# A change to a kernel

A Trainium2 kernel in Tile for eight cores. Each change is traced through the code before it is run; then its result is given, and at the end why.

## The inputs

From the reference program:

~~~python
kernel_name = 'mk_cond_seq_d2_seqx_r4_335717'
~~~

The reference program's inputs, by name, type and shape, before any split over the cores:

~~~text
x: bfloat16 [4, 512, 256]
cond_2048: bfloat16 [4, 512]
mask_BxSx1_fk1: bfloat16 [4, 512, 1]
mask_BxS_ff1: bfloat16 [4, 512]
L0_cond_ln_w: bfloat16 [256]
L0_cond_ln_b: bfloat16 [256]
L0_cond_Wq: bfloat16 [256, 256]
L0_cond_bq: bfloat16 [256]
L0_cond_Wk: bfloat16 [256, 256]
L0_cond_bk: bfloat16 [256]
L0_cond_Wv: bfloat16 [256, 256]
L0_cond_bv: bfloat16 [256]
L0_cond_W_emb: bfloat16 [512, 512]
L0_cond_b_emb: bfloat16 [512]
L0_cond_ln2_w: bfloat16 [256]
L0_cond_ln2_b: bfloat16 [256]
L0_cond_W_out: bfloat16 [256, 256]
L0_cond_b_out: bfloat16 [256]
L1_cond_norm_w: bfloat16 [256]
L1_cond_norm_b: bfloat16 [256]
L1_cond_q_w: bfloat16 [256, 256]
L1_cond_q_b: bfloat16 [256]
L1_cond_k_w: bfloat16 [256, 256]
L1_cond_k_b: bfloat16 [256]
L1_cond_v_w: bfloat16 [256, 256]
L1_cond_v_b: bfloat16 [256]
L1_cond_emb_w: bfloat16 [512, 512]
L1_cond_emb_b: bfloat16 [512]
L1_cond_sb_norm_w: bfloat16 [256]
L1_cond_sb_norm_b: bfloat16 [256]
L1_cond_out_w: bfloat16 [256, 256]
L1_cond_out_b: bfloat16 [256]
~~~

## The kernel

This version passes the check below.

~~~python
import concourse.bass as bass
from concourse import mybir
from concourse.libnrt import CoreAddress, get_dma_mask_from_physical
from concourse.replica_groups import logical_to_physical_core_id
BF = mybir.dt.bfloat16
F32 = mybir.dt.float32
ACTF = mybir.ActivationFunctionType
ALU = mybir.AluOpType
AX = mybir.AxisListType
PAIR = ("core_a", "core_b")
SHIFT = 40.0
RLO, RHI = 1e-30, 1e20
def input_shard_spec():
    return {
        "x": (PAIR, "hbm", None),
        "cond_2048": (PAIR, None),
        "mask_BxSx1_fk1": (PAIR, "hbm", None),
        "mask_BxS_ff1": (PAIR, "hbm"),
    }
def _phys(arm, rank):
    return logical_to_physical_core_id(arm.logical - arm.logical % 8 + rank, arm.node_id_4)
def _route(arm, rank):
    dst = _phys(arm, rank)
    a = CoreAddress.from_physical(dst)
    mask = get_dma_mask_from_physical(_phys(arm, arm.logical % 8), dst)
    return dict(pid=a.pnc, routing_id=a.rid, dma_engine_mask=mask)
def _to_rank0_total(arm):
    dst = _phys(arm, 0)
    return sum(bin(get_dma_mask_from_physical(_phys(arm, r), dst)).count("1") for r in range(8))
def kernel(tc, ins, outs):
    with tc.sbuf_pool(name="sb", bufs=1) as sb, tc.psum_pool(name="ps", bufs=1) as psp:
        _body(tc, ins, outs[0], sb, psp)
def _body(tc, ins, out, sb, psp):
    nc = tc.nc
    V, S, G, T = nc.vector, nc.scalar, nc.gpsimd, nc.tensor
    ET = mybir.EngineType
    count = [0]
    def sbt(shape, dt, name):
        return sb.tile(shape, dt, name=name, tag=name)
    def ps(bank, shape, dt=F32):
        count[0] += 1
        n = f"p{count[0]}"
        return psp.tile(shape, dt, name=n, tag=n, offset=bank * 2048)
    eb = sbt([128, 2, 4], F32, "eb")
    ap_ = sbt([128, 2, 128], BF, "ap")
    kp = sbt([128, 2, 2, 256], BF, "kp")
    ve = sbt([128, 4, 16, 17], BF, "ve")
    all0 = sbt([128, 8, 256], BF, "all0")
    all1 = sbt([128, 8, 256], BF, "all1")
    def col(name, n=2):
        t = sbt([128, n], BF, "c_" + name)
        nc.sync.dma_start(out=t[:], in_=ins[name].rearrange("(c p) -> p c", p=128))
        return t
    def row(name, n=256):
        t = sbt([128, n], BF, "r_" + name)
        nc.sync.dma_start(out=t[:], in_=ins[name].rearrange("(o n) -> o n", o=1).broadcast_to([128, n]))
        return t
    def wt(name, k=2, n=256):
        t = sbt([128, k, n], BF, "w_" + name)
        nc.sync.dma_start(out=t[:], in_=ins[name].rearrange("(c p) n -> p c n", p=128))
        return t
    x = sbt([128, 2, 256], BF, "x")
    nc.sync.dma_start(out=x[:], in_=ins["x"][0].rearrange("(t p) d -> p t d", p=128))
    lnw0 = col("L0_cond_ln_w")
    lnb0 = col("L0_cond_ln_b")
    cnd = sbt([128, 4], BF, "cnd")
    nc.sync.dma_start(out=cnd[:], in_=ins["cond_2048"][0].rearrange("(c p) -> p c", p=128))
    m0 = ins["mask_BxSx1_fk1"][0].rearrange("t o -> (t o)")
    mkb = sbt([128, 256], BF, "mkb")
    nc.sync.dma_start(out=mkb[:], in_=m0.rearrange("(o n) -> o n", o=1).broadcast_to([128, 256]))
    wk0 = wt("L0_cond_Wk")
    wq0 = wt("L0_cond_Wq")
    bq0 = row("L0_cond_bq")
    wv0 = wt("L0_cond_Wv")
    bv0 = row("L0_cond_bv")
    mkc0 = sbt([128, 2], BF, "mkc0")
    nc.sync.dma_start(out=mkc0[:], in_=m0.rearrange("(t p) -> p t", p=128))
    wemb0 = wt("L0_cond_W_emb", 4, 512)
    bemb0 = col("L0_cond_b_emb", 4)
    bout0 = row("L0_cond_b_out")
    ln2w0 = col("L0_cond_ln2_w")
    ln2b0 = col("L0_cond_ln2_b")
    wout0 = wt("L0_cond_W_out")
    lnw1 = col("L1_cond_norm_w")
    lnb1 = col("L1_cond_norm_b")
    wk1 = wt("L1_cond_k_w")
    wq1 = wt("L1_cond_q_w")
    qb1 = col("L1_cond_q_b")
    wv1 = wt("L1_cond_v_w")
    bv1 = row("L1_cond_v_b")
    mkc1 = sbt([128, 2], BF, "mkc1")
    nc.sync.dma_start(out=mkc1[:], in_=ins["mask_BxS_ff1"][0].rearrange("(t p) -> p t", p=128))
    wemb1 = wt("L1_cond_emb_w", 4, 512)
    bemb1 = row("L1_cond_emb_b", 512)
    ln2w1 = row("L1_cond_sb_norm_w")
    ln2b1 = row("L1_cond_sb_norm_b")
    bout1 = row("L1_cond_out_b")
    wout1 = wt("L1_cond_out_w")
    ident = sbt([128, 128], BF, "ident")
    G.memset(ident[:], 0.0)
    G.affine_select(out=ident[:], in_=ident[:], compare_op=ALU.not_equal, fill=1.0, base=0,
                    pattern=[[-1, 128]], channel_multiplier=1)
    zero = sbt([128, 512], BF, "zero")
    V.memset(zero[:], 0.0)
    ones = sbt([128, 128], BF, "ones")
    V.memset(ones[:], 1.0)
    mhalf = sbt([128, 1], F32, "mhalf")
    V.memset(mhalf[:], -0.5)
    bdm = sbt([128, 128], F32, "bdm")
    V.memset(bdm[:], 0.0)
    ind = sbt([128, 4], BF, "ind")
    V.memset(ind[:], 0.0)
    for j in range(4):
        V.memset(bdm[32 * j:32 * j + 32, 32 * j:32 * j + 32], 1.0)
        V.memset(ind[32 * j:32 * j + 32, j:j + 1], 1.0)
    par = sbt([128, 2], F32, "par")
    for i in range(2):
        V.tensor_reduce(par[:, i:i + 1], ident[:].rearrange("p (a b c) -> p a b c", a=4, b=2)[:, :, i, :],
                        AX.XY, ALU.add)
    cc_cm = tc.collective(replica_groups=[list(range(8))],
                          shared_outs=[eb[:, 1, :], ap_[:], kp[:, 1], ve[:, 2:4], all0[:], all1[:]], sems=6)
    cc = cc_cm.__enter__()
    def exchange(dst, src, sem):
        for arm in tc.SwitchCoreId([ET.Pool], n=128):
            cc.remote_dma(dst, src, remote_sem=cc.sems[sem], **_route(arm, (arm.logical % 8) ^ 1))
        cc.wait_inc(cc.sems[sem], 16, acquire=[dst])
    def warm(bank, k, n=512):
        d = ps(bank, [128, 512])
        for _ in range(k):
            T.matmul(d[:, 0:n], zero[:, 0:128], zero[:, 0:n], start=True, stop=True)
    def tof(eng, c, n, name):
        t = sbt([128, n], F32, name)
        if eng is S:
            S.copy(t[:], c)
        else:
            eng.tensor_copy(t[:], c)
        return t
    class Stats:
        def __init__(self, src, name, pr=slice(0, 128)):
            self.src, self.pr = src, pr
            self.st = sbt([128, 6], F32, name + "st")
            self.mv = sbt([128, 2], F32, name + "mv")
            self.rs = sbt([128, 1], F32, name + "rs")
        def bn(self):
            V.bn_stats(self.st[self.pr], self.src)
            return self
        def aggr(self):
            V.bn_aggr(self.mv[self.pr], self.st[self.pr])
            return self
        def rstd(self):
            V.tensor_scalar(self.mv[self.pr, 1:2], self.mv[self.pr, 1:2], 1e-5, None, ALU.add)
            G.tensor_tensor(self.rs[self.pr], self.mv[self.pr, 1:2], mhalf[self.pr], ALU.pow)
            return self
        def __getitem__(self, i):
            return (self.mv, self.rs)[i][self.pr]
    def stats(src, name):
        return Stats(src, name).bn().aggr().rstd()
    def norm(dst, src, ms):
        V.tensor_scalar(dst, src, ms[0][:, 0:1], ms[1], ALU.subtract, ALU.mult)
    with tc.manual_schedule(engines={ET.PE, ET.Activation, ET.DVE, ET.Pool}):
        warm(7, 9)
        lw0 = tof(S, lnw0[:], 2, "lw0")
        lb0 = tof(S, lnb0[:], 2, "lb0")
        cth = sbt([128, 4], F32, "cth")
        sc = sbt([128, 4], BF, "sc")
        scb = sbt([128, 4, 128], BF, "scb")
        S.activation(cth[:], cnd[:], ACTF.Tanh, scale=0.5)
        mbb = sbt([128, 256], F32, "mbb")
        S.activation(mbb[:], mkb[:], ACTF.Copy, bias=-1e6, scale=1e6)
        def ln_T(srcs, w, b, dst, nm, filler):
            h = sbt([128, 2, 256], BF, nm + "h")
            ms = [stats(srcs[t], f"{nm}{t}") for t in range(2)]
            p = [[ps(2 * t + d, [128, 128], BF) for d in range(2)] for t in range(2)]
            for t in range(2):
                norm(h[:, t, :], srcs[t], ms[t])
                for d in range(2):
                    T.transpose(p[t][d][:], h[:, t, d * 128:(d + 1) * 128], ident[:])
                filler(t)
            for t in range(2):
                tk = slice(t * 128, (t + 1) * 128)
                V.tensor_scalar(dst[:, 0, tk], p[t][0][:], w[:, 0:1], b[:, 0:1], ALU.mult, ALU.add)
                S.activation(dst[:, 1, tk], p[t][1][:], ACTF.Identity, bias=b[:, 1:2], scale=w[:, 1:2])
        x0 = sbt([128, 2, 256], BF, "x0")
        ln_T([x[:, 0, :], x[:, 1, :]], lw0, lb0, x0, "l0", lambda t: warm(7, 1))
        def proj_tok(p, w, xs, t, brow):
            T.matmul(p, ident[:], brow[:], start=True, stop=False)
            for d in range(2):
                T.matmul(p, xs[:, d, t * 128:(t + 1) * 128], w[:, d, :], start=False, stop=d == 1)
        G.tensor_scalar(cth[:], cth[:], 1.0, 0.5, ALU.add, ALU.mult)
        G.tensor_tensor(sc[:], cth[:], cnd[:], ALU.mult)
        mk0 = tof(G, mkc0[:], 2, "mk0")
        G.tensor_copy(scb[:], sc[:].unsqueeze(2).broadcast_to([128, 4, 128]))
        pkT = [ps(4 + c, [128, 256]) for c in range(2)]
        for t in range(2):
            for c in range(2):
                for d in range(2):
                    T.matmul(pkT[c][:, t * 128:(t + 1) * 128], wk0[:, d, c * 128:(c + 1) * 128],
                             x0[:, d, t * 128:(t + 1) * 128], start=d == 0, stop=d == 1)
        pq = [ps(6 + t, [128, 256]) for t in range(2)]
        pv = [ps(t, [128, 256]) for t in range(2)]
        for t in range(2):
            proj_tok(pq[t][:], wq0, x0, t, bq0)
        for t in range(2):
            proj_tok(pv[t][:], wv0, x0, t, bv0)
        kT = sbt([128, 2, 256], F32, "kT")
        kmx = sbt([128, 2], F32, "kmx")
        ekT = sbt([128, 2, 256], BF, "ekT")
        for c in range(2):
            V.tensor_tensor_reduce(kT[:, c, :], pkT[c][:], mbb[:], 1.0, -3e38, ALU.add, ALU.max, kmx[:, c:c + 1])
            V.tensor_scalar(eb[:, 0, c:c + 1], kmx[:, c:c + 1], -1.0, None, ALU.mult)
            S.activation(ekT[:, c, :], kT[:, c, :], ACTF.Exp, bias=eb[:, 0, c:c + 1], scale=1.0,
                         accum_out=eb[:, 0, 2 + c:3 + c])
        exchange(eb[:, 1, :], eb[:, 0, :], 0)
        qmx = sbt([128, 2, 8], F32, "qmx")
        qs = sbt([128, 2, 8, 32], F32, "qs")
        qe = sbt([128, 2, 256], BF, "qe")
        def qsub(t):
            pqt = pq[t][:].rearrange("p (h d) -> p h d", d=32)
            V.tensor_reduce(qmx[:, t, :], pqt, AX.X, ALU.max)
            V.tensor_tensor(qs[:, t], pqt, qmx[:, t, :].unsqueeze(2).broadcast_to([128, 8, 32]), ALU.subtract)
        pke = [ps(2 + c, [128, 2, 128], BF) for c in range(2)]
        ke = sbt([128, 2, 2, 128], BF, "ke")
        vv = sbt([128, 2, 256], BF, "vv")
        for c in range(2):
            for t in range(2):
                T.transpose(pke[c][:, t, :], ekT[:, c, t * 128:(t + 1) * 128], ident[:])
        qsub(0)
        S.activation(vv[:, 0, :], pv[0][:], ACTF.Copy, scale=mk0[:, 0:1])
        V.tensor_copy(ke[:, 0], pke[0][:])
        S.copy(ke[:, 1], pke[1][:])
        S.activation(vv[:, 1, :], pv[1][:], ACTF.Copy, scale=mk0[:, 1:2])
        qsub(1)
        pc0 = ps(5, [128, 4])
        pa = ps(4, [128, 2, 128])
        for g in range(2):
            for t in range(2):
                T.matmul(pa[:, g, :], ke[:, g, t, :], vv[:, t, g * 128:(g + 1) * 128], start=t == 0, stop=t == 1)
        for t in range(2):
            S.activation(qe[:, t, :], qs[:, t].rearrange("p h d -> p (h d)"), ACTF.Exp)
        ff = sbt([128, 2, 2], F32, "ff")
        tot = sbt([128, 2], F32, "tot")
        fs = sbt([128, 2, 2], F32, "fs")
        V.tensor_tensor(tot[:], eb[:, 0, 0:2], eb[:, 1, 0:2], ALU.min)
        V.tensor_tensor(ff[:], tot[:].unsqueeze(1).broadcast_to([128, 2, 2]), eb[:, :, 0:2], ALU.subtract)
        S.activation(ff[:], ff[:], ACTF.Exp)
        ao = sbt([128, 2, 128], BF, "ao")
        V.tensor_tensor(ao[:], pa[:], bdm[:].unsqueeze(1).broadcast_to([128, 2, 128]), ALU.mult)
        exchange(ap_[:], ao[:], 1)
        for j in range(4):
            for k in range(4):
                T.matmul(pc0[:, j:j + 1], wemb0[:, k, j * 128:(j + 1) * 128], sc[:, k:k + 1], start=k == 0, stop=k == 3)
        pqe = [ps(6 + g, [128, 256], BF) for g in range(2)]
        qeT = sbt([128, 2, 256], BF, "qeT")
        for g in range(2):
            for t in range(2):
                T.transpose(pqe[g][:, t * 128:(t + 1) * 128], qe[:, t, g * 128:(g + 1) * 128], ident[:])
        V.tensor_tensor(fs[:], ff[:], eb[:, :, 2:4], ALU.mult)
        V.tensor_tensor(tot[:], fs[:, 0, :], fs[:, 1, :], ALU.add)
        V.reciprocal(tot[:], tot[:])
        V.tensor_copy(qeT[:, 0, :], pqe[0][:])
        S.copy(qeT[:, 1, :], pqe[1][:])
        V.tensor_tensor(fs[:], ff[:], tot[:].unsqueeze(1).broadcast_to([128, 2, 2]), ALU.mult)
        pqs = ps(2, [128, 2, 2, 4])
        rq = sbt([128, 2, 2, 4], F32, "rq")
        for t in range(2):
            for g in range(2):
                T.matmul(pqs[:, t, g, :], qeT[:, g, t * 128:(t + 1) * 128], ind[:], start=True, stop=True)
        qT = sbt([128, 2, 2, 256], BF, "qT")
        for g in range(2):
            V.tensor_scalar(qT[:, 0, g, :], qeT[:, g, :], fs[:, 0, g:g + 1], None, ALU.mult)
        for g in range(2):
            V.tensor_scalar(qT[:, 1, g, :], qeT[:, g, :], fs[:, 1, g:g + 1], None, ALU.mult)
        V.reciprocal(rq[:], pqs[:])
        def cond_mm(wemb, bemb, bank):
            p = ps(bank, [128, 512])
            T.matmul(p[:], ident[:], bemb[:], start=True, stop=False)
            for k in range(4):
                T.matmul(p[:], scb[:, k, :], wemb[:, k, :], start=False, stop=k == 3)
            return p
        def cond_ab(p, w2, b2, nm):
            e = sbt([128, 512], F32, nm + "e")
            A = sbt([128, 256], F32, nm + "A")
            B = sbt([128, 256], F32, nm + "B")
            S.activation(e[:, 0:256], p[:, 0:256], ACTF.Copy, bias=1.0)
            S.copy(e[:, 256:512], p[:, 256:512])
            G.tensor_tensor(A[:], e[:, 0:256], w2[:], ALU.mult)
            G.tensor_tensor(B[:], e[:, 0:256], b2[:], ALU.mult)
            G.tensor_tensor(B[:], B[:], e[:, 256:512], ALU.add)
            return A, B
        xb = sbt([128, 2, 256], F32, "xb")
        for t in range(2):
            G.tensor_tensor(xb[:, t, :], x[:, t, :], bout0[:], ALU.add)
        e0 = sbt([128, 4], F32, "e0")
        A0 = sbt([128, 2], F32, "A0")
        B0 = sbt([128, 2], F32, "B0")
        V.tensor_tensor(e0[:], pc0[:], bemb0[:], ALU.add)
        G.tensor_scalar(A0[:], e0[:, 0:2], 1.0, None, ALU.add)
        G.tensor_tensor(B0[:], A0[:], ln2b0[:], ALU.mult)
        G.tensor_tensor(A0[:], A0[:], ln2w0[:], ALU.mult)
        G.tensor_tensor(B0[:], B0[:], e0[:, 2:4], ALU.add)
        py = [ps(t, [128, 2, 128]) for t in range(2)]
        for t in range(2):
            T.matmul(py[t][:].rearrange("p g l -> p (g l)"), zero[:, 0:128], zero[:, 0:256], start=True, stop=False,
                     skip_group_check=True)
        for t in range(2):
            for g in range(2):
                T.matmul(py[t][:, g, :], qT[:, 0, g, t * 128:(t + 1) * 128], ao[:, g, :], start=False, stop=False,
                         skip_group_check=True)
        for t in range(2):
            for g in range(2):
                T.matmul(py[t][:, g, :], qT[:, 1, g, t * 128:(t + 1) * 128], ap_[:, g, :], start=False, stop=True,
                         skip_group_check=True)
        class StyleU:
            def __init__(self, y, AB, nm, pr=slice(0, 128)):
                self.y, self.AB, self.pr = y, AB, pr
                self.ms = Stats(y, nm, pr)
                self.za = sbt([128, 256], F32, nm + "za")
                self.u = sbt([128, 256], BF, nm + "u")
            def center(self):
                V.scalar_tensor_tensor(self.za[self.pr], self.y, self.ms[0][:, 0:1], self.AB[0][self.pr],
                                       ALU.subtract, ALU.mult)
                return self
            def finish(self):
                V.scalar_tensor_tensor(self.u[self.pr], self.za[self.pr], self.ms[1], self.AB[1][self.pr],
                                       ALU.mult, ALU.add)
                return self.u
        def style_u(y, AB, nm):
            su = StyleU(y, AB, nm)
            su.ms.bn().aggr().rstd()
            return su.center()
        def style_tr(u, banks):
            pp = [ps(b, [128, 2, 128], BF) for b in banks]
            for p in pp:
                for d in range(2):
                    T.transpose(p[:, d, :], u[:, d * 128:(d + 1) * 128], ident[:])
            return pp
        def style_th(pp, nm):
            th = sbt([128, 2, 128], F32, nm + "t")
            S.activation(th[:], pp[0][:], ACTF.Tanh, scale=0.5)
            return th
        def style_out(pp, th, wout, bank, nm):
            hT = sbt([128, 2, 128], BF, nm + "hT")
            V.scalar_tensor_tensor(hT[:], th[:], 1.0, pp[1][:], ALU.add, ALU.mult)
            po = ps(bank, [128, 256])
            for d in range(2):
                T.matmul(po[:], hT[:, d, :], wout[:, d, :], start=d == 0, stop=d == 1)
            return po
        def residual(dst, po, base):
            V.scalar_tensor_tensor(dst, po[:], 0.5, base, ALU.mult, ALU.add)
        x1 = sbt([128, 2, 256], F32, "x1")
        yn = sbt([128, 2, 256], F32, "yn")
        def y_norm(t):
            V.tensor_tensor(yn[:, t, :].rearrange("p (h l) -> p h l", h=8),
                            py[t][:].rearrange("p g (h l) -> p (g h) l", h=4),
                            rq[:, t].rearrange("p g h -> p (g h)").unsqueeze(2).broadcast_to([128, 8, 32]), ALU.mult)
        zn = sbt([128, 2, 256], BF, "zn")
        h0 = sbt([128, 2, 2, 128], BF, "h0")
        po0 = [ps(4 + 3 * t, [128, 256]) for t in range(2)]
        def z_tail(t, ms):
            norm(zn[:, t, :], yn[:, t, :], ms)
            pz = [ps(b, [128, 128], BF) for b in ((2, 3), (5, 6))[t]]
            for d in range(2):
                T.transpose(pz[d][:], zn[:, t, d * 128:(d + 1) * 128], ident[:])
            for d in range(2):
                S.activation(h0[:, t, d, :], pz[d][:], ACTF.Silu, bias=B0[:, d:d + 1], scale=A0[:, d:d + 1])
            for d in range(2):
                T.matmul(po0[t][:], h0[:, t, d, :], wout0[:, d, :], start=d == 0, stop=d == 1)
        y_norm(0)
        ms0 = Stats(yn[:, 0, :], "s00").bn()
        y_norm(1)
        ms0.aggr().rstd()
        ms1 = Stats(yn[:, 1, :], "s01").bn().aggr().rstd()
        z_tail(0, ms0)
        z_tail(1, ms1)
        po0, po1 = po0
        junk = sbt([128, 1], F32, "junk")
        S.activation(junk[:], mhalf[:], ACTF.Exp)
        pc1 = cond_mm(wemb1, bemb1, 0)
        V.tensor_tensor(x1[:, 0, :], po0[:], xb[:, 0, :], ALU.add)
        lw1 = tof(G, lnw1[:], 2, "lw1")
        lb1 = tof(G, lnb1[:], 2, "lb1")
        mk1 = tof(G, mkc1[:], 2, "mk1")
        qbp = sbt([128, 2, 2], F32, "qbp")
        for c in range(2):
            for i in range(2):
                G.tensor_tensor(qbp[:, c, i:i + 1], qb1[:, c:c + 1], par[:, i:i + 1], ALU.mult)
        G.tensor_copy(ve[:, 0:2, :, 16], mkc1[:].unsqueeze(2).broadcast_to([128, 2, 16]))
        xo = sbt([128, 2, 256], BF, "xo")
        h1 = sbt([128, 2, 256], BF, "h1")
        pt = [[ps(b + d, [128, 128], BF) for d in range(2)] for b in (2, 5)]
        def l1_tr(t):
            for d in range(2):
                T.transpose(pt[t][d][:], h1[:, t, d * 128:(d + 1) * 128], ident[:])
        def l1_ev(t):
            tk = slice(t * 128, (t + 1) * 128)
            V.tensor_scalar(xo[:, 0, tk], pt[t][0][:], lw1[:, 0:1], lb1[:, 0:1], ALU.mult, ALU.add)
            S.activation(xo[:, 1, tk], pt[t][1][:], ACTF.Identity, bias=lb1[:, 1:2], scale=lw1[:, 1:2])
        m0_ = Stats(x1[:, 0, :], "l10").bn()
        V.tensor_tensor(x1[:, 1, :], po1[:], xb[:, 1, :], ALU.add)
        m0_.aggr().rstd()
        m1_ = Stats(x1[:, 1, :], "l11").bn().aggr().rstd()
        AB1 = cond_ab(pc1, ln2w1, ln2b1, "e1")
        norm(h1[:, 0, :], x1[:, 0, :], m0_)
        l1_tr(0)
        norm(h1[:, 1, :], x1[:, 1, :], m1_)
        l1_ev(0)
        l1_tr(1)
        l1_ev(1)
        def proj_T(bank, w, c):
            p = ps(bank, [128, 256])
            for d in range(2):
                T.matmul(p[:], w[:, d, c * 128:(c + 1) * 128], xo[:, d, :], start=d == 0, stop=d == 1)
            return p
        qp = sbt([128, 2, 2, 256], BF, "qp")
        def q_dve(p, c, i):
            V.tensor_scalar(qp[:, c, i, :], p[:], par[:, i:i + 1], qbp[:, c, i:i + 1], ALU.mult, ALU.add)
        def q_act(p, c, i):
            S.activation(qp[:, c, i, :], p[:], ACTF.Identity, bias=qbp[:, c, i:i + 1], scale=par[:, i:i + 1])
        pq0 = proj_T(7, wq1, 0)
        pq0b = proj_T(1, wq1, 0)
        pk0 = proj_T(4, wk1, 0)
        pk1 = proj_T(2, wk1, 1)
        q_dve(pq0, 0, 0)
        q_act(pq0b, 0, 1)
        S.copy(kp[:, 0, 0, :], pk0[:])
        S.copy(kp[:, 0, 1, :], pk1[:])
        exchange(kp[:, 1], kp[:, 0], 2)
        pq1 = proj_T(1, wq1, 1)
        fin = [sbt([128, 256], BF, f"fin{n}") for n in range(2)]
        units = ([(n, 0, 0, g) for n in range(2) for g in range(4)] + [(0, 0, 1, g) for g in range(4)] +
                 [(0, 1, c, g) for c in range(2) for g in range(4)] + [(1, 0, 1, g) for g in range(4)] +
                 [(1, 1, c, g) for c in range(2) for g in range(4)])
        groups = [units[i:i + 3] for i in range(0, 32, 3)]
        yb = [ps(n, [128, 16, 17]) for n in range(2)]
        pend = []
        def qk(i):
            us = groups[i]
            p = ps(5 - 3 * (i % 2), [128, 3, 2, 2, 128])
            P = sb.tile([128, 3, 2, 2, 128], BF, name=f"P{i}", tag="P", bufs=3)
            for mt in range(2):
                for s_, (nt, kh, c, g) in enumerate(us):
                    T.matmul(p[:, s_, mt, :, :], kp[32 * g:32 * g + 32, kh, c, mt * 128:(mt + 1) * 128],
                             qp[32 * g:32 * g + 32, c, :, nt * 128:(nt + 1) * 128], start=True, stop=True,
                             tile_position=(32 * g, 0))
            S.activation(P[:, 0:len(us)], p[:, 0:len(us)], ACTF.Exp, bias=-SHIFT)
            return P
        def av(i, P):
            for s_, (nt, kh, c, g) in enumerate(groups[i]):
                for j in range(2):
                    h = 8 * c + 2 * g + j
                    for mt in range(2):
                        T.matmul(yb[nt][:, h, :], P[:, s_, mt, j, :], ve[:, 2 * kh + mt, h, :], start=False,
                                 stop=kh == 1 and mt == 1, skip_group_check=True)
        def yzero(nt):
            T.matmul(yb[nt][:].rearrange("p h l -> p (h l)"), zero[:, 0:128], zero[:, 0:272], start=True, stop=False,
                     skip_group_check=True)
        xb1 = sbt([128, 2, 256], F32, "xb1")
        y1 = sbt([128, 2, 256], F32, "y1")
        ry = sbt([128, 2, 16], F32, "ry")
        okt = sbt([128, 36], F32, "okt")
        flag = [sbt([1, 1], mybir.dt.int32, f"flag{nt}") for nt in range(2)]
        def range_ok(nt):
            lo = 16 - 16 * nt
            cl = sbt([128, 16], F32, f"cl{nt}")
            okr = sbt([128, 1], F32, f"okr{nt}")
            okb = sbt([128, 1], BF, f"okb{nt}")
            V.tensor_scalar(cl[:], ry[:, nt, :], RLO, RHI, ALU.max, ALU.min)
            if nt == 0:
                mm = sbt([128, 4], F32, "mm")
                V.tensor_tensor(mm[:], ve[:, :, 0, 16], ve[:, :, 0, 16], ALU.mult)
                V.tensor_tensor(okt[:, 32:36], mm[:], ve[:, :, 0, 16], ALU.is_equal)
            V.tensor_tensor(okt[:, lo:lo + 16], cl[:], ry[:, nt, :], ALU.is_equal)
            V.tensor_reduce(okr[:], okt[:, lo:36], AX.X, ALU.min)
            V.tensor_copy(okb[:], okr[:])
            return okb
        def flag_mm(okb, bank):
            pf = ps(bank, [1, 1])
            T.matmul(pf[:], okb[:], ones[:, 0:1], start=True, stop=True)
            return pf
        def set_flag(nt, pf):
            V.tensor_scalar(flag[nt][:], pf[:], 127.5, None, ALU.is_lt)
        def slow_path():
            mb = sbt([128, 4], F32, "mb")
            mh = sbt([128, 2, 4], BF, "mh")
            V.tensor_scalar(mb[:], ve[:, :, 0, 16], 1.0, 1e6, ALU.subtract, ALU.mult)
            V.tensor_copy(mh[:, 0], mb[:])
            V.tensor_tensor(mh[:, 1], mb[:], mh[:, 0], ALU.subtract)
            dg = sbt([128, 2, 4, 128], BF, "dg")
            pm = ps(7, [128, 512])
            for i in range(2):
                V.tensor_tensor(dg[:, i], ident[:].unsqueeze(1).broadcast_to([128, 4, 128]),
                                mh[:, i].unsqueeze(2).broadcast_to([128, 4, 128]), ALU.mult)
                T.matmul(pm[:], ones[:], dg[:, i].rearrange("p m n -> p (m n)"), start=i == 0, stop=i == 1)
            mbs = sbt([128, 512], F32, "mbs")
            V.tensor_copy(mbs[:], pm[:])
            mx = sbt([128, 2, 16], F32, "mx")
            for h in range(16):
                c, g, j = h // 8, h // 2 % 4, h % 2
                for nt in range(2):
                    pS = ps(2 + nt, [128, 512])
                    T.matmul(pS[:], qp[32 * g:32 * g + 32, c, j, nt * 128:(nt + 1) * 128],
                             kp[32 * g:32 * g + 32, :, c, :], start=True, stop=True, tile_position=(32 * g, 0))
                    sS = sb.tile([128, 512], F32, name=f"sS{h}{nt}", tag="sS", bufs=2)
                    V.tensor_tensor_reduce(sS[:], pS[:], mbs[:], 1.0, -3e38, ALU.add, ALU.max, mx[:, nt, h:h + 1])
            V.tensor_scalar(mx[:], mx[:], -1.0, None, ALU.mult)
            mxs = sbt([128, 2, 4, 2, 16], BF, "mxs")
            for b in range(4):
                V.tensor_copy(mxs[:, :, b, 0], mx[:])
                V.tensor_tensor(mxs[:, :, b, 1], mx[:], mxs[:, :, b, 0], ALU.subtract)
            pmt = ps(4, [128, 2, 128], BF)
            for nt in range(2):
                T.transpose(pmt[:, nt, :], mxs[:, nt].rearrange("p b i h -> p (b i h)"), ident[:])
            mT = sbt([128, 256], BF, "mT")
            V.tensor_copy(mT[:], pmt[:].rearrange("p t n -> p (t n)"))
            sel = sbt([128, 16], F32, "sel")
            V.tensor_reduce(sel[:], ident[:].rearrange("p (b h) -> p h b", b=8), AX.X, ALU.add)
            mr = sbt([128, 16, 256], BF, "mr")
            V.tensor_tensor(mr[:], mT[:].unsqueeze(1).broadcast_to([128, 16, 256]),
                            sel[:].unsqueeze(2).broadcast_to([128, 16, 256]), ALU.mult)
            vp = sbt([128, 4, 16, 32], BF, "vp")
            V.memset(vp[:], 0.0)
            V.memset(vp[:, :, :, 16], 1.0)
            V.tensor_copy(vp[:, :, :, 0:16], ve[:, :, :, 0:16])
            yT = sbt([128, 4, 256], BF, "yT")
            pyt = [ps(nt, [128, 4, 4, 32], BF) for nt in range(2)]
            for p in range(8):
                c, g, k = p // 4, p % 4, p % 2
                if k == 0:
                    pY = ps(5 + p // 2 % 2, [128, 512])
                for m in range(4):
                    kh, mt = m // 2, m % 2
                    pT = ps(2 + m % 2, [128, 512])
                    T.matmul(pT[:], kp[32 * g:32 * g + 32, kh, c, mt * 128:(mt + 1) * 128],
                             qp[32 * g:32 * g + 32, c, :, :].rearrange("p j n -> p (j n)"), start=True, stop=False,
                             tile_position=(32 * g, 0))
                    T.matmul(pT[:], ones[32 * g:32 * g + 32, :],
                             mr[32 * g:32 * g + 32, 2 * p:2 * p + 2, :].rearrange("p j n -> p (j n)"),
                             start=False, stop=True, tile_position=(32 * g, 0))
                    pe = sb.tile([128, 512], BF, name=f"pe{p}{m}", tag="pe", bufs=2)
                    S.activation(pe[:], pT[:], ACTF.Exp, bias=mb[:, m:m + 1])
                    T.matmul(pY[64 * k:64 * k + 64, :], vp[:, m, 2 * p:2 * p + 2, :].rearrange("p j l -> p (j l)"), pe[:],
                             start=m == 0, stop=m == 3, tile_position=(0, 64 * k))
                for j in range(2):
                    pr = slice(64 * k + 32 * j, 64 * k + 32 * j + 32)
                    V.tensor_copy(yT[pr, p // 2, :], pY[pr, 256 * j:256 * j + 256])
                if k == 1:
                    for nt in range(2):
                        T.transpose(pyt[nt][:, p // 2].rearrange("p k l -> p (k l)"),
                                    yT[:, p // 2, nt * 128:(nt + 1) * 128], ident[:])
            for nt in range(2):
                yn_ = pyt[nt][:].rearrange("p q k l -> p (q k) l")
                rs = sbt([128, 16], F32, f"slr{nt}")
                V.reciprocal(rs[:], yn_[:, :, 16])
                V.tensor_tensor(y1[:, nt, :].rearrange("p (h l) -> p h l", h=16), yn_[:, :, 0:16],
                                rs[:].unsqueeze(2).broadcast_to([128, 16, 16]), ALU.mult)
                us = style_u(y1[:, nt, :], AB1, f"sl{nt}").finish()
                pp = style_tr(us, (7,)) * 2
                th = style_th(pp, f"sl{nt}")
                po = style_out(pp, th, wout1, 2, f"sl{nt}")
                residual(fin[nt][:], po, xb1[:, nt, :])
        def tail_norm(nt):
            V.reciprocal(ry[:, nt, :], yb[nt][:, :, 16])
            V.tensor_tensor(y1[:, nt, :].rearrange("p (h l) -> p h l", h=16), yb[nt][:, :, 0:16],
                            ry[:, nt, :].unsqueeze(2).broadcast_to([128, 16, 16]), ALU.mult)
            return style_u(y1[:, nt, :], AB1, f"s1{nt}")
        def send(nt, cond):
            dst = (all0, all1)[nt]
            for arm in tc.SwitchCoreId([ET.Pool], n=128):
                with tc.If(cond):
                    cc.rebase()
                    cc.remote_dma(dst[:, arm.logical % 8, :], fin[nt][:], remote_sem=cc.sems[4 + nt], **_route(arm, 0))
        def settle(nt):
            dst = (all0, all1)[nt]
            for arm in tc.SwitchCoreId([ET.Pool], n=128):
                if arm.logical % 8 == 0:
                    cc.wait_inc(cc.sems[4 + nt], _to_rank0_total(arm), acquire=[dst[:]])
        Ps = {0: qk(0), 1: qk(1)}
        for i in range(2):
            q_dve(pq1, 1, i)
        pvb = ps(0, [128, 2, 256])
        pv1 = [pvb[:, t, :] for t in range(2)]
        for t in range(2):
            proj_tok(pv1[t], wv1, xo, t, bv1)
        for t in range(2):
            V.tensor_scalar(ve[:, t, :, 0:16], pv1[t].rearrange("p (h l) -> p h l", h=16), mk1[:, t:t + 1], None,
                            ALU.mult)
        exchange(ve[:, 2:4], ve[:, 0:2], 3)
        last = len(groups) - 1
        done0 = max(i for i, g in enumerate(groups) if any(u[0] == 0 for u in g))
        for i in range(len(groups)):
            if i == done0 + 2:
                u0 = fu.finish()
                pz = style_tr(u0, (0,)) * 2
                th0 = style_th(pz, "s10")
            if i + 2 <= last:
                Ps[i + 2] = qk(i + 2)
            if i == 0:
                yzero(0)
                yzero(1)
            if i == done0 + 3:
                po = style_out(pz, th0, wout1, 0, "s10")
                residual(fin[0][:], po, xb1[:, 0, :])
                set_flag(0, flag_mm(okb0, 0))
                fl0 = nc.values_load(flag[0][:], engines=[ET.Pool], min_val=0, max_val=1)
                send(0, fl0 == 0)
            av(i, Ps.pop(i))
            if i == 2:
                for t in range(2):
                    G.tensor_tensor(xb1[:, t, :], x1[:, t, :], bout1[:], ALU.add)
            if i == done0:
                fu = tail_norm(0)
                okb0 = range_ok(0)
        fu = tail_norm(1)
        u1 = fu.finish()
        okb1 = range_ok(1)
        S.activation(junk[:], mhalf[:], ACTF.Silu)
        warm(2, 5)
        ppt = style_tr(u1, (3,))
        pf1 = flag_mm(okb1, 5)
        hT1 = sbt([128, 2, 128], BF, "hT1")
        S.activation(hT1[:], ppt[0][:], ACTF.Silu)
        set_flag(1, pf1)
        po = ps(4, [128, 256])
        for d in range(2):
            T.matmul(po[:], hT1[:, d, :], wout1[:, d, :], start=d == 0, stop=d == 1)
        V.tensor_tensor(fin[1][:], po[:], xb1[:, 1, :], ALU.add)
        fl1 = nc.values_load(flag[1][:], engines=[ET.Pool], min_val=0, max_val=1)
        send(1, fl1 == 0)
        fl = nc.values_load(flag[1][:], engines=[ET.PE, ET.Activation, ET.DVE, ET.Pool], min_val=0, max_val=1)
        with tc.If(fl == 1):
            slow_path()
        for nt in range(2):
            send(nt, (fl0, fl)[nt] == 1)
            settle(nt)
    cc_cm.__exit__(None, None, None)
    ov = out.rearrange("b (h t p) d -> t p (b h) d", h=2, t=2)
    pid = nc.sync.partition_id()
    with tc.If(pid == 0):
        for nt in range(2):
            nc.sync.dma_start(out=ov[nt], in_=(all0, all1)[nt][:])
~~~

## The check

Each version is built for the chip and then run in the instruction-level simulator with its race detector on. The run must end, and the outputs must be finite and agree with the reference within bounds. A version can fail by a data race, a semaphore race, a deadlock, NaN or inf, wrong values, a read of memory that it has not written, or a refusal by the build. The simulator fills memory that was never written with NaN and refuses most reads of bytes that still belong to an earlier tile. Tile gives a tile its slot at its first write; tiles of one tag take their slots in the order in which the code first writes them, while other ready work may be reordered; a deadlock over slots is found when the kernel is built.

## Change 1, to the kernel above

~~~diff
--- before.py
+++ after.py
@@ -118,7 +118,7 @@
         V.tensor_reduce(par[:, i:i + 1], ident[:].rearrange("p (a b c) -> p a b c", a=4, b=2)[:, :, i, :],
                         AX.XY, ALU.add)
     cc_cm = tc.collective(replica_groups=[list(range(8))],
-                          shared_outs=[eb[:, 1, :], ap_[:], kp[:, 1], ve[:, 2:4], all0[:], all1[:]], sems=6)
+                          shared_outs=[eb[:, 1, :], ap_[:], kp[:, 1], ve[:, 2:4], all0[:], all1[:]], sems=7)
     cc = cc_cm.__enter__()
     def exchange(dst, src, sem):
         for arm in tc.SwitchCoreId([ET.Pool], n=128):
@@ -356,13 +356,14 @@
         zn = sbt([128, 2, 256], BF, "zn")
         h0 = sbt([128, 2, 2, 128], BF, "h0")
         po0 = [ps(4 + 3 * t, [128, 256]) for t in range(2)]
-        def z_tail(t, ms):
+        pz0 = [[ps(b, [128, 128], BF) for b in bs] for bs in ((2, 3), (5, 6))]
+        def z_tr(t, ms):
             norm(zn[:, t, :], yn[:, t, :], ms)
-            pz = [ps(b, [128, 128], BF) for b in ((2, 3), (5, 6))[t]]
-            for d in range(2):
-                T.transpose(pz[d][:], zn[:, t, d * 128:(d + 1) * 128], ident[:])
-            for d in range(2):
-                S.activation(h0[:, t, d, :], pz[d][:], ACTF.Silu, bias=B0[:, d:d + 1], scale=A0[:, d:d + 1])
+            for d in range(2):
+                T.transpose(pz0[t][d][:], zn[:, t, d * 128:(d + 1) * 128], ident[:])
+        def z_out(t):
+            for d in range(2):
+                S.activation(h0[:, t, d, :], pz0[t][d][:], ACTF.Silu, bias=B0[:, d:d + 1], scale=A0[:, d:d + 1])
             for d in range(2):
                 T.matmul(po0[t][:], h0[:, t, d, :], wout0[:, d, :], start=d == 0, stop=d == 1)
         y_norm(0)
@@ -370,8 +371,10 @@
         y_norm(1)
         ms0.aggr().rstd()
         ms1 = Stats(yn[:, 1, :], "s01").bn().aggr().rstd()
-        z_tail(0, ms0)
-        z_tail(1, ms1)
+        z_tr(0, ms0)
+        z_tr(1, ms1)
+        z_out(0)
+        z_out(1)
         po0, po1 = po0
         junk = sbt([128, 1], F32, "junk")
         S.activation(junk[:], mhalf[:], ACTF.Exp)
@@ -426,59 +429,83 @@
         S.copy(kp[:, 0, 1, :], pk1[:])
         exchange(kp[:, 1], kp[:, 0], 2)
         pq1 = proj_T(1, wq1, 1)
-        fin = [sbt([128, 256], BF, f"fin{n}") for n in range(2)]
-        units = ([(n, 0, 0, g) for n in range(2) for g in range(4)] + [(0, 0, 1, g) for g in range(4)] +
-                 [(0, 1, c, g) for c in range(2) for g in range(4)] + [(1, 0, 1, g) for g in range(4)] +
-                 [(1, 1, c, g) for c in range(2) for g in range(4)])
-        groups = [units[i:i + 3] for i in range(0, 32, 3)]
-        yb = [ps(n, [128, 16, 17]) for n in range(2)]
-        pend = []
+        fin = [sbt([128, 256], BF, f"fin{n}") for n in range(4)]
+        chunks = [(0, 0, 128), (1, 0, 64), (1, 64, 64)]
+        whole = lambda kh, c: [(0, kh, c, g) for g in range(4)]
+        half = lambda ch, kh: [(ch, kh, c, g) for g in range(4) for c in range(2)]
+        units = (whole(0, 0) + half(1, 0) + whole(0, 1) + whole(1, 0) + whole(1, 1) + half(1, 1) + half(2, 0) +
+                 half(2, 1))
+        groups, cap, used = [[]], 3, 0
+        for u in units:
+            w = 4 * chunks[u[0]][2]
+            if used + w > 512 * cap:
+                groups.append([])
+                cap, used = 5 - cap, 0
+            groups[-1].append((used, u))
+            used += w
+        last = len(groups) - 1
+        done = [max(i for i, gr in enumerate(groups) if any(u[0] == ch for _, u in gr)) for ch in range(3)]
+        yb = [ps(n, [128, 16, 17]) for n in (0, 1, 0)]
         def qk(i):
-            us = groups[i]
-            p = ps(5 - 3 * (i % 2), [128, 3, 2, 2, 128])
-            P = sb.tile([128, 3, 2, 2, 128], BF, name=f"P{i}", tag="P", bufs=3)
+            odd = i % 2
+            n = max(o + 4 * chunks[u[0]][2] for o, u in groups[i])
+            p = ps(5 - 2 * odd, [128, 1536 - 512 * odd])
+            P = sb.tile([128, 1536], BF, name=f"P{i}", tag="P", bufs=3)
             for mt in range(2):
-                for s_, (nt, kh, c, g) in enumerate(us):
-                    T.matmul(p[:, s_, mt, :, :], kp[32 * g:32 * g + 32, kh, c, mt * 128:(mt + 1) * 128],
-                             qp[32 * g:32 * g + 32, c, :, nt * 128:(nt + 1) * 128], start=True, stop=True,
+                for o, (ch, kh, c, g) in groups[i]:
+                    nt, t0, w = chunks[ch]
+                    T.matmul(p[:, o + 2 * w * mt:o + 2 * w * (mt + 1)],
+                             kp[32 * g:32 * g + 32, kh, c, mt * 128:(mt + 1) * 128],
+                             qp[32 * g:32 * g + 32, c, :, nt * 128 + t0:nt * 128 + t0 + w], start=True, stop=True,
                              tile_position=(32 * g, 0))
-            S.activation(P[:, 0:len(us)], p[:, 0:len(us)], ACTF.Exp, bias=-SHIFT)
+            S.activation(P[:, 0:n], p[:, 0:n], ACTF.Exp, bias=-SHIFT)
             return P
         def av(i, P):
-            for s_, (nt, kh, c, g) in enumerate(groups[i]):
+            for o, (ch, kh, c, g) in groups[i]:
+                nt, t0, w = chunks[ch]
                 for j in range(2):
                     h = 8 * c + 2 * g + j
                     for mt in range(2):
-                        T.matmul(yb[nt][:, h, :], P[:, s_, mt, j, :], ve[:, 2 * kh + mt, h, :], start=False,
-                                 stop=kh == 1 and mt == 1, skip_group_check=True)
-        def yzero(nt):
-            T.matmul(yb[nt][:].rearrange("p h l -> p (h l)"), zero[:, 0:128], zero[:, 0:272], start=True, stop=False,
+                        a = o + w * (2 * mt + j)
+                        T.matmul(yb[ch][t0:t0 + w, h, :], P[:, a:a + w], ve[:, 2 * kh + mt, h, :], start=False,
+                                 stop=kh == 1 and mt == 1, skip_group_check=True, tile_position=(0, t0))
+        def yzero(ch):
+            T.matmul(yb[ch][:].rearrange("p h l -> p (h l)"), zero[:, 0:128], zero[:, 0:272], start=True, stop=False,
                      skip_group_check=True)
         xb1 = sbt([128, 2, 256], F32, "xb1")
         y1 = sbt([128, 2, 256], F32, "y1")
         ry = sbt([128, 2, 16], F32, "ry")
         okt = sbt([128, 36], F32, "okt")
-        flag = [sbt([1, 1], mybir.dt.int32, f"flag{nt}") for nt in range(2)]
-        def range_ok(nt):
-            lo = 16 - 16 * nt
-            cl = sbt([128, 16], F32, f"cl{nt}")
-            okr = sbt([128, 1], F32, f"okr{nt}")
-            okb = sbt([128, 1], BF, f"okb{nt}")
-            V.tensor_scalar(cl[:], ry[:, nt, :], RLO, RHI, ALU.max, ALU.min)
-            if nt == 0:
-                mm = sbt([128, 4], F32, "mm")
-                V.tensor_tensor(mm[:], ve[:, :, 0, 16], ve[:, :, 0, 16], ALU.mult)
-                V.tensor_tensor(okt[:, 32:36], mm[:], ve[:, :, 0, 16], ALU.is_equal)
-            V.tensor_tensor(okt[:, lo:lo + 16], cl[:], ry[:, nt, :], ALU.is_equal)
+        cl = sbt([128, 2, 16], F32, "cl")
+        V.memset(okt[:], 1.0)
+        flag = [sbt([1, 1], mybir.dt.int32, f"flag{n}") for n in range(2)]
+        def part(ch):
+            nt, t0, w = chunks[ch]
+            return nt, slice(t0, t0 + w)
+        def range_clip(ch):
+            nt, pr = part(ch)
+            V.tensor_scalar(cl[pr, nt, :], ry[pr, nt, :], RLO, RHI, ALU.max, ALU.min)
+        def range_eq(ch):
+            nt, pr = part(ch)
+            V.tensor_tensor(okt[pr, 16 - 16 * nt:32 - 16 * nt], cl[pr, nt, :], ry[pr, nt, :], ALU.is_equal)
+        def mask_eq():
+            mm = sbt([128, 4], F32, "mm")
+            V.tensor_tensor(mm[:], ve[:, :, 0, 16], ve[:, :, 0, 16], ALU.mult)
+            V.tensor_tensor(okt[:, 32:36], mm[:], ve[:, :, 0, 16], ALU.is_equal)
+        def range_min(lo):
+            okr = sbt([128, 1], F32, f"okr{lo}")
             V.tensor_reduce(okr[:], okt[:, lo:36], AX.X, ALU.min)
+            return okr
+        def range_bf(okr, lo):
+            okb = sbt([128, 1], BF, f"okb{lo}")
             V.tensor_copy(okb[:], okr[:])
             return okb
         def flag_mm(okb, bank):
             pf = ps(bank, [1, 1])
             T.matmul(pf[:], okb[:], ones[:, 0:1], start=True, stop=True)
             return pf
-        def set_flag(nt, pf):
-            V.tensor_scalar(flag[nt][:], pf[:], 127.5, None, ALU.is_lt)
+        def set_flag(n, pf):
+            V.tensor_scalar(flag[n][:], pf[:], 127.5, None, ALU.is_lt)
         def slow_path():
             mb = sbt([128, 4], F32, "mb")
             mh = sbt([128, 2, 4], BF, "mh")
@@ -557,84 +584,134 @@
                 pp = style_tr(us, (7,)) * 2
                 th = style_th(pp, f"sl{nt}")
                 po = style_out(pp, th, wout1, 2, f"sl{nt}")
-                residual(fin[nt][:], po, xb1[:, nt, :])
-        def tail_norm(nt):
-            V.reciprocal(ry[:, nt, :], yb[nt][:, :, 16])
-            V.tensor_tensor(y1[:, nt, :].rearrange("p (h l) -> p h l", h=16), yb[nt][:, :, 0:16],
-                            ry[:, nt, :].unsqueeze(2).broadcast_to([128, 16, 16]), ALU.mult)
-            return style_u(y1[:, nt, :], AB1, f"s1{nt}")
-        def send(nt, cond):
-            dst = (all0, all1)[nt]
+                residual(fin[2 + nt][:], po, xb1[:, nt, :])
+        def y_recip(ch):
+            nt, pr = part(ch)
+            V.reciprocal(ry[pr, nt, :], yb[ch][pr, :, 16])
+        def y_scale(ch):
+            nt, pr = part(ch)
+            w = pr.stop - pr.start
+            V.tensor_tensor(y1[pr, nt, :].rearrange("p (h l) -> p h l", h=16), yb[ch][pr, :, 0:16],
+                            ry[pr, nt, :].unsqueeze(2).broadcast_to([w, 16, 16]), ALU.mult)
+            return StyleU(y1[pr, nt, :], AB1, f"s1{ch}", pr)
+        def u_tr(ch, u, bank):
+            nt, pr = part(ch)
+            w = pr.stop - pr.start
+            pz = ps(bank, [128, 2, w], BF)
+            for d in range(2):
+                T.transpose(pz[:, d, :], u[pr, d * 128:(d + 1) * 128], ident[pr, pr])
+            return pz
+        def w_out(ch, hT, bank):
+            nt, pr = part(ch)
+            po = ps(bank, [128, 256])
+            for d in range(2):
+                T.matmul(po[pr], hT[:, d, :], wout1[:, d, :], start=d == 0, stop=d == 1, tile_position=(0, pr.start))
+            return po
+        def silu_out(ch, pz, bank):
+            nt, pr = part(ch)
+            hT = sbt([128, 2, pr.stop - pr.start], BF, f"hT{ch}")
+            S.activation(hT[:], pz[:], ACTF.Silu)
+            po = w_out(ch, hT, bank)
+            return po
+        def add_x(ch, po):
+            nt, pr = part(ch)
+            V.tensor_tensor(fin[nt][pr], po[pr], xb1[pr, nt, :], ALU.add)
+        def send(chs, cond, off=0):
             for arm in tc.SwitchCoreId([ET.Pool], n=128):
                 with tc.If(cond):
                     cc.rebase()
-                    cc.remote_dma(dst[:, arm.logical % 8, :], fin[nt][:], remote_sem=cc.sems[4 + nt], **_route(arm, 0))
-        def settle(nt):
-            dst = (all0, all1)[nt]
+                    for ch in chs:
+                        nt, pr = part(ch)
+                        cc.remote_dma((all0, all1)[nt][pr, arm.logical % 8, :], fin[nt + off][pr],
+                                      remote_sem=cc.sems[4 + ch], **_route(arm, 0))
+        def settle(ch):
+            nt, pr = part(ch)
             for arm in tc.SwitchCoreId([ET.Pool], n=128):
                 if arm.logical % 8 == 0:
-                    cc.wait_inc(cc.sems[4 + nt], _to_rank0_total(arm), acquire=[dst[:]])
-        Ps = {0: qk(0), 1: qk(1)}
+                    cc.wait_inc(cc.sems[4 + ch], _to_rank0_total(arm), acquire=[(all0, all1)[nt][pr]])
+        Ps = {0: qk(0)}
         for i in range(2):
             q_dve(pq1, 1, i)
         pvb = ps(0, [128, 2, 256])
         pv1 = [pvb[:, t, :] for t in range(2)]
-        for t in range(2):
-            proj_tok(pv1[t], wv1, xo, t, bv1)
+        proj_tok(pv1[0], wv1, xo, 0, bv1)
+        Ps[1] = qk(1)
+        proj_tok(pv1[1], wv1, xo, 1, bv1)
         for t in range(2):
             V.tensor_scalar(ve[:, t, :, 0:16], pv1[t].rearrange("p (h l) -> p h l", h=16), mk1[:, t:t + 1], None,
                             ALU.mult)
         exchange(ve[:, 2:4], ve[:, 0:2], 3)
-        last = len(groups) - 1
-        done0 = max(i for i, g in enumerate(groups) if any(u[0] == 0 for u in g))
-        for i in range(len(groups)):
-            if i == done0 + 2:
-                u0 = fu.finish()
-                pz = style_tr(u0, (0,)) * 2
-                th0 = style_th(pz, "s10")
+        dA, dB, dC = done
+        for i in range(last + 1):
+            if i == dA + 2:
+                pzA = u_tr(0, suA.finish(), 2)
+                thA = style_th([pzA], "s10")
             if i + 2 <= last:
                 Ps[i + 2] = qk(i + 2)
             if i == 0:
                 yzero(0)
                 yzero(1)
-            if i == done0 + 3:
-                po = style_out(pz, th0, wout1, 0, "s10")
-                residual(fin[0][:], po, xb1[:, 0, :])
-                set_flag(0, flag_mm(okb0, 0))
-                fl0 = nc.values_load(flag[0][:], engines=[ET.Pool], min_val=0, max_val=1)
-                send(0, fl0 == 0)
             av(i, Ps.pop(i))
             if i == 2:
                 for t in range(2):
                     G.tensor_tensor(xb1[:, t, :], x1[:, t, :], bout1[:], ALU.add)
-            if i == done0:
-                fu = tail_norm(0)
-                okb0 = range_ok(0)
-        fu = tail_norm(1)
-        u1 = fu.finish()
-        okb1 = range_ok(1)
+            if i == dA:
+                y_recip(0)
+                suA = y_scale(0)
+                suA.ms.bn().aggr().rstd()
+                suA.center()
+                range_clip(0)
+                mask_eq()
+                range_eq(0)
+                okb0 = range_bf(range_min(16), 16)
+                yzero(2)
+            if i == dB:
+                y_recip(1)
+                suB = y_scale(1)
+                suB.ms.bn().aggr().rstd()
+                suB.center()
+                range_clip(1)
+                range_eq(1)
+                set_flag(0, flag_mm(okb0, 1))
+                poA = style_out([pzA, pzA], thA, wout1, 2, "s10")
+                residual(fin[0][:], poA, xb1[:, 0, :])
+                flA = nc.values_load(flag[0][:], engines=[ET.Pool], min_val=0, max_val=1)
+                send([0], flA == 0)
+                uB = suB.finish()
+            if i == last - 1:
+                pzB = u_tr(1, uB, 1)
         S.activation(junk[:], mhalf[:], ACTF.Silu)
-        warm(2, 5)
-        ppt = style_tr(u1, (3,))
+        poB = silu_out(1, pzB, 2)
+        y_recip(2)
+        range_clip(2)
+        suC = y_scale(2)
+        range_eq(2)
+        suC.ms.bn()
+        okr = range_min(0)
+        suC.ms.aggr()
+        okb1 = range_bf(okr, 0)
+        suC.ms.rstd()
         pf1 = flag_mm(okb1, 5)
-        hT1 = sbt([128, 2, 128], BF, "hT1")
-        S.activation(hT1[:], ppt[0][:], ACTF.Silu)
+        suC.center()
         set_flag(1, pf1)
-        po = ps(4, [128, 256])
-        for d in range(2):
-            T.matmul(po[:], hT1[:, d, :], wout1[:, d, :], start=d == 0, stop=d == 1)
-        V.tensor_tensor(fin[1][:], po[:], xb1[:, 1, :], ALU.add)
+        add_x(1, poB)
+        pzC = u_tr(2, suC.finish(), 3)
+        poC = silu_out(2, pzC, 4)
+        add_x(2, poC)
         fl1 = nc.values_load(flag[1][:], engines=[ET.Pool], min_val=0, max_val=1)
-        send(1, fl1 == 0)
+        send([1, 2], fl1 == 0)
         fl = nc.values_load(flag[1][:], engines=[ET.PE, ET.Activation, ET.DVE, ET.Pool], min_val=0, max_val=1)
         with tc.If(fl == 1):
             slow_path()
-        for nt in range(2):
-            send(nt, (fl0, fl)[nt] == 1)
-            settle(nt)
+        send([0], flA == 1, 2)
+        settle(0)
+        send([1, 2], fl == 1, 2)
+        settle(1)
+        settle(2)
     cc_cm.__exit__(None, None, None)
     ov = out.rearrange("b (h t p) d -> t p (b h) d", h=2, t=2)
     pid = nc.sync.partition_id()
     with tc.If(pid == 0):
-        for nt in range(2):
-            nc.sync.dma_start(out=ov[nt], in_=(all0, all1)[nt][:])
+        nc.sync.dma_start(out=ov[0], in_=all0[:])
+        for a in (0, 64):
+            nc.sync.dma_start(out=ov[1][a:a + 64], in_=all1[a:a + 64])
~~~

### Trace

1. The diff, in order:
- `sems=6` becomes `sems=7`.
- `z_tail` splits into `z_tr` and `z_out`. `pz0` sits in banks (2,3) and (5,6); `po0` stays in 4 and 7.
- `fin` grows to four tiles. Query tiles become chunks (0,0,128), (1,0,64), (1,64,64), and groups are packed by columns.
- `yb` holds three tiles, in banks 0, 1, 0. `qk`/`av` use flat offsets.
- `okt` gets a memset; the range helpers work on partition slices.
- The slow path writes `fin[2 + nt]`.
- The tail becomes `y_recip`, `y_scale`, `u_tr`, `w_out`, `silu_out`, `add_x`.
- `send` and `settle` use semaphores 4, 5, 6; the output store of `all1` is halved.

2. z hunk. Does issuing both transposes before both Silus break a bank? `z_tr(0)` writes 2 and 3, `z_tr(1)` writes 5 and 6. Earlier tenants were `pqs` (2, read by `V.reciprocal(rq[:], pqs[:])`), `pke[1]` (3), `pc0` (5, read for `e0`) and `pqe[0]` (6), all read earlier in the code. The four banks are distinct, so nothing is overwritten before its Silu.

3. Groups by hand; a whole unit is 512 columns, a half 256, and cap alternates 1536, 1024.
- g0: three of `whole(0,0)`. g1: its g=3 plus two halves (g=0, c=0 and 1). g2: six halves.
- g3: two of `whole(0,1)`. g4: two of those plus one of `whole(1,0)`. g5: two more. g6: one plus two of `whole(1,1)`. g7: the last two.
- g8: six of `half(1,1)`. g9: two of those, two of `half(2,0)`. g10: six. g11: four of `half(2,1)`. g12: four.

Total 6·1536 + 6·1024 + 1024 = 16384, matching 16·512 + 32·256. So `last=12` and `done=[7, 9, 12]`.

4. `qk` banks: even groups take 5-7, odd groups 3-4. Each product is 256 or 128 columns at a multiple of its width, so none crosses 512. Do two row tiles share a bank? The Trainium skill's PSUM page says writes from different row tiles into one bank collide. `half` runs `for g ... for c`, so two consecutive halves share g and together fill 512 columns. In g1, offset 0 is g=3 (bank 3), offsets 512 and 768 are both g=0 (bank 4). In g2 the pairs are g=1, 2, 3. g8 to g12 also start on pair boundaries. One row tile per bank in each group; reuse two groups later waits for the Exp.

5. Does g12, only 1024 wide in a 1536 tile, expose unwritten columns? `n` is the maximum end, 1024; Exp reads `p[:, 0:n]` and `av` reads nothing beyond.

6. Layout of P. `qk` writes block mt at `o + 2*w*mt` with j outer and w inner; `av` reads `a = o + w * (2 * mt + j)`. For w=64, mt=1, j=1: o+192 on both sides. Three slots serve P: at trip i, P(i), P(i+1) and new P(i+2); the third slot was freed by `av(i-1)`. No slot cycle.

7. Is `qp` for c=1 written before g1 needs it? `Ps[1] = qk(1)` now follows `q_dve(pq1, 1, i)`, and `kp[:, 0, 1]` is copied earlier. The move covers exactly the new need. kh=1 first appears in g4, issued at i=2, after exchanges 2 and 3.

8. Accumulators. `yzero(0)` follows the reads of `pvb`; `yzero(1)` follows those of `pq1`. At i=7 `yzero(2)` takes bank 0 after `y_recip(0)` and `y_scale(0)`, the last readers of `yb[0]`. Chunk 2 begins in g9, so its zero precedes it, and bits are set for all four quadrants. Outputs go to partitions 0:64 of bank 1 and 64:128 of bank 0; `tile_position=(0, t0)` equals the output's start partition, as the skill's TensorE page requires.

9. Bank 2 and bank 1 in the tail. At i=9 (`dA + 2`) `pzA` is written in bank 2; later in that trip `style_out` reads it into hT, then po takes bank 2. `thA` exists by then. Bank 1: `flag_mm(okb0, 1)` comes after `y_scale(1)`; `pzB` comes at i=11, after `set_flag(0, ...)`. After the loop poB takes bank 2 (poA read by `residual`), pf1 bank 5, pzC bank 3, poC bank 4, whose Exps were issued earlier. No waiting tile is needed by an earlier instruction.

10. Partial partitions. For chunk 2, `u[64:128, ...]` and `ident[64:128, 64:128]` both start at 64, and that diagonal block is an identity. The transpose names no tile position; the skill places the row tile by the operands' start partition, and 64 is legal. Outputs are 64 bf16, an even aligned run. `po[64:128]` uses column 64. Vector inputs in `y_scale`, `center` and `finish` start together in one quadrant. `add_x` reads only the written half of po.

11. Does `range_min` meet unwritten `okt`? The memset fills it; `range_min(16)` follows `mask_eq` and `range_eq(0)`, and `range_min(0)` follows `range_eq(1)` and `range_eq(2)`. Values are complete, as is `ry[:, 1]` in halves.

12. Final arithmetic. Chunk 0 keeps the tanh form with factor 0.5; chunks 1 and 2 use Silu with no factor and add `xb1`. Consistent.

13. Sends. Indices 4, 5, 6 fit seven semaphores. Chunks 1 and 2 land on disjoint partitions of `all1`. Each rank sends each chunk once: flag 1 includes chunk 0's columns, so flA=1 implies the slow path ran and `fin[2]`, `fin[3]` are written. If flA=0 and fl=1, chunk 0 went out fast and only `fin[3]` is sent. `settle` expects the mask total per chunk, and the mask is the same. One `cc.rebase()` now precedes two remote DMAs; its definition is not printed. The two 64-row stores match the two acquires.

14. SBUF growth is about 1 KiB for `fin` plus small tiles. Names `s10`, `s11`, `s12`, `hT1`, `hT2`, `okr16`, `okr0` do not collide.

15. No fault follows from the printed lines. The riskiest new access is the pair of half-width score products sharing a PSUM bank, closed by `for g in range(4) for c in range(2)` keeping one row tile per bank. The residual doubt is the single rebase for two remote DMAs. A pass is forecast.

Verdict before the run: it passes the check (chance of passing: 77 in 100).

### Result

The version passed the check.

## Why change 1 passed

A near version deadlocked:

~~~text
concourse.bass_interp.DeadlockException: Deadlock detected!
Tile p56_1364 (needed by I-1365, InstMatmult from kernel.py::504) is waiting for a slot of tag 'p56' (without tag= or offset=, a tile's tag is its name) of pool 'ps' (bufs=1); live tiles on the bytes of that tag's free slots: p54_1318.
If tiles on the same bytes must be live at the same time, give one of them other bytes, for example with offset= or a larger ring window.
Core 0, ins I-1366, InstTensorScalarPtr from kernel.py::507 deadlocked waiting for instruction I-1365, InstMatmult from kernel.py::504 to complete in instruction I-1366
[cut]
~~~

From that version to this one:

~~~diff
--- before.py
+++ after.py
@@ -432,7 +432,8 @@
         fin = [sbt([128, 256], BF, f"fin{n}") for n in range(4)]
         chunks = [(0, 0, 128), (1, 0, 64), (1, 64, 64)]
-        order = [(0, 0, 0), (1, 0, 0), (0, 0, 1), (1, 0, 1), (0, 1, 0), (0, 1, 1), (1, 1, 0), (1, 1, 1),
-                 (2, 0, 0), (2, 0, 1), (2, 1, 0), (2, 1, 1)]
-        units = [(ch, kh, c, g) for ch, kh, c in order for g in range(4)]
+        whole = lambda kh, c: [(0, kh, c, g) for g in range(4)]
+        half = lambda ch, kh: [(ch, kh, c, g) for g in range(4) for c in range(2)]
+        units = (whole(0, 0) + half(1, 0) + whole(0, 1) + whole(1, 0) + whole(1, 1) + half(1, 1) + half(2, 0) +
+                 half(2, 1))
         groups, cap, used = [[]], 3, 0
         for u in units:
@@ -629,11 +630,12 @@
                 if arm.logical % 8 == 0:
                     cc.wait_inc(cc.sems[4 + ch], _to_rank0_total(arm), acquire=[(all0, all1)[nt][pr]])
-        Ps = {0: qk(0), 1: qk(1)}
+        Ps = {0: qk(0)}
         for i in range(2):
             q_dve(pq1, 1, i)
         pvb = ps(0, [128, 2, 256])
         pv1 = [pvb[:, t, :] for t in range(2)]
-        for t in range(2):
-            proj_tok(pv1[t], wv1, xo, t, bv1)
+        proj_tok(pv1[0], wv1, xo, 0, bv1)
+        Ps[1] = qk(1)
+        proj_tok(pv1[1], wv1, xo, 1, bv1)
         for t in range(2):
             V.tensor_scalar(ve[:, t, :, 0:16], pv1[t].rearrange("p (h l) -> p h l", h=16), mk1[:, t:t + 1], None,
@@ -671,5 +673,5 @@
                 range_clip(1)
                 range_eq(1)
-                set_flag(0, flag_mm(okb0, 2))
+                set_flag(0, flag_mm(okb0, 1))
                 poA = style_out([pzA, pzA], thA, wout1, 2, "s10")
                 residual(fin[0][:], poA, xb1[:, 0, :])
~~~

The easiest place to break is bank 2 in the trip `i == dB`. There dA is 7 and dB is 9, so `pzA = u_tr(0, suA.finish(), 2)` opens bank 2 in that same trip. Its last reader is the `V.scalar_tensor_tensor` in `style_out([pzA, pzA], thA, wout1, 2, "s10")`, after `set_flag`.

The passing line `set_flag(0, flag_mm(okb0, 1))` uses bank 1. Its tile `yb[1]` was last read by `y_recip(1)` and `y_scale(1)`, both earlier.

The near version wrote `flag_mm(okb0, 2)`. Counting the `ps` calls there gives p54 for `pzA`, p55 for `qk(11)` and p56 for the flag tile. The message agrees: p56, needed by matmult I-1365, waits on live p54, and I-1366, whose type matches `set_flag`, waits on I-1365. On the Vector engine `set_flag` stands ahead of the only instruction that could free `pzA`, so the circle closes.

The message gives the rule: tiles live together may not share bytes. That the Vector order is kept as written under `tc.manual_schedule` is inferred from the code. The build found the cycle, so that version gave no program for a chip; the passing version has not been run on one here.

The trace in hindsight. The forecast was right. Step 9 decided it: it puts `flag_mm(okb0, 1)` after `y_scale(1)` and lets poA take bank 2 only once `pzA` has been read; the near version asked for its flag tile in bank 2 before that read. Step 14 undercounts the SBUF growth: the third `StyleU` adds `s12za`, 1 KiB a partition, and `s12u`, 512 bytes, which together exceed the 1 KiB of the two new `fin` tiles; nothing in the result turned on it. Recounted: done is [7, 9, 12] and the columns total 16384. Step 13 rested on an unprinted line, the definition of `cc.rebase()`; the pass settles in the simulator that one rebase before two remote DMAs is accepted. Step 15 closes the row-tile question from the order of the units; nothing printed shows that the check tests for such a collision. Whether the slow path ran under the check is not shown.

To carry over. When a small result is placed in a PSUM bank by hand under a manual schedule, check that the bank's current tile has its last reader ahead of the new tile's first consumer on the same engine.
